# A change to a kernel

A Trainium2 kernel in raw Bass. Each change is traced through the code before it is run; then its result is given, and at the end why.

## The inputs

From the reference program:

~~~python
kernel_name = 'mk_seq_postln_d2_jaxref_r8_93d863'
~~~

The reference program's inputs, by name, type and shape:

~~~text
L0_attn_x: float32 [16, 512, 128]
L0_attn_Wq: float32 [128, 128]
L0_attn_Wk: float32 [128, 128]
L0_attn_Wv: float32 [256, 128]
L0_attn_Wg: float32 [256, 128]
L0_attn_Wo: float32 [128, 256]
L0_attn_g_norm_w: float32 [64]
L0_ffn_router_kernel_DE: float32 [128, 8]
L0_ffn_kernel_gating_EDF: float32 [8, 128, 256]
L0_ffn_kernel_up_EDF: float32 [8, 128, 256]
L0_ffn_kernel_down_EFD: float32 [8, 256, 128]
L1_attn_Wq: float32 [8, 16, 16]
L1_attn_Wk: float32 [8, 16, 16]
L1_attn_Wv: float32 [8, 16, 16]
L1_attn_W1: float32 [128, 128]
L1_attn_W2: float32 [128, 128]
L1_attn_gn_w: float32 [128]
L1_attn_gn_b: float32 [128]
L1_ffn_Wg: float32 [128, 8]
L1_ffn_W1: float32 [8, 128, 512]
L1_ffn_W3: float32 [8, 128, 512]
L1_ffn_W2: float32 [8, 512, 128]
~~~

## The kernel

This version passes the check below. Parts that the changes do not touch are left out, as marked.

~~~python
import concourse.bass as bass
from concourse import mybir
from contextlib import ExitStack
P = 128
SEQS, T, D = 16, 512, 128
CH = T // P
TILES = SEQS * CH
TOKENS = SEQS * T
E, TOPK = 8, 2
ROWS = 256
STEPS = TOKENS * TOPK // ROWS + E - 1
EARLY = 11
SURE = (EARLY * T * TOPK - E * (ROWS - 1) + ROWS - 1) // ROWS
EARLY_STEPS = EARLY * T * TOPK // ROWS + E - 1
REGION = TOKENS + ROWS
WIDE = D + 2
# ... lines 17 to 26 left out
U32 = mybir.dt.uint32
# ... lines 28 to 31 left out
    def __init__(self, n, half, odd, quarter=None, slot=None):
        self.n, self.half, self.odd, self.quarter, self.slot = n, half, odd, quarter, slot
# ... lines 34 to 41 left out
def wait_count(eng, sem, n):
    if isinstance(n, int) and n <= 0:
        return
    eng.wait_ge(sem, n)
class Chain:
# ... lines 47 to 49 left out
        self.eng, self.t, self.k = eng, t, 0
    def link(self, ins):
        self.k += 1
        ins.then_inc(self.sem, 1)
        self.eng.wait_ge(self.sem, self.t.n * self.per + self.k)
# ... lines 55 to 57 left out
def run_steps(eng, first, last, count, lags, body, between=(), unroll=2):
# ... lines 59 to 69 left out
def build(nc, x, x_T, w_proj, wo, gnorm, rope, router0, gate0, up0, down0,
# ... lines 71 to 78 left out
    with whole:
# ... lines 80 to 89 left out
        xres = keep("xres", [P, TILES, D])
        top_l = keep("top_l", [P, SEQS, TOPK * CH])
        logits = keep("logits", [P, TILES, E])
        w_top = keep("w_top", [P, SEQS, TOPK * CH])
        base = keep("base", [P, E])
        c_steps = keep("c_steps", [1, STEPS])
        c_place = keep("c_place", [P, TOPK, TILES])
# ... lines 97 to 112 left out
        sent_sems = [[whole.enter_context(nc.semaphore(f"sent{l}{i}")) for i in range(2)] for l in range(2)]
# ... lines 114 to 132 left out
        def wait_apart(eng, at=4):
            if eng is nc.gpsimd:
                return nc.gpsimd.tensor_tensor(mark[:, at:at + 1], c_half[0:1, 0:1], c_half[0:1, 0:1], ALU.add)
            return nc.vector.memset(mark[:, at:at + 1], 0.0)
        class InverseRoot:
            ROUNDS = 3
            LINKS = 2 + 3 * ROUNDS
            def __init__(self, name, sb, sem, n):
                self.half = sb(name + "_half", [P, n])
# ... lines 142 to 145 left out
            def compute(self, dve, v, t):
                L = self.chain.link
                self.chain.start(dve, t)
                nc.vector.tensor_scalar(self.half[:], v[:], -0.5, None, ALU.mult)
# ... lines 150 to 152 left out
                for _ in range(self.ROUNDS):
                    L(nc.vector.tensor_tensor(self.sq[:], self.y[:], self.y[:], ALU.mult))
                    L(nc.vector.tensor_tensor(self.sq[:], self.sq[:], self.half[:], ALU.mult))
# ... lines 156 to 158 left out
        class Norm:
# ... lines 160 to 188 left out
            def apply(self, act, r, to, t, done):
                act.wait_ge(self.inv, t.n + 1)
                for c in range(CH):
                    last = nc.scalar.activation(to[:, c, :], r[:, c, :], ACT.Identity, bias=self.bias[t.odd][:, c:c + 1],
                                                scale=self.rstd[t.odd][:, c:c + 1])
                last.then_inc(done, 1)
        class CenteredNorm:
# ... lines 196 to 221 left out
            def apply(self, act, r, to, t, done):
                act.wait_ge(self.inv, t.n + 1)
                for c in range(CH):
                    last = nc.scalar.activation(to[:, c, :], r[:, c, :], ACT.Copy, scale=self.rstd[t.odd][:, c:c + 1])
                last.then_inc(done, 1)
        class Router:
            def __init__(self, name, sb, sem, w_router, keep_logits):
                self.w, self.keep_logits = w_router, keep_logits
                self.dif = [sb(f"{name}_dif{i}", [P, CH]) for i in range(2)]
                self.th = [sb(f"{name}_th{i}", [P, CH]) for i in range(2)]
# ... lines 232 to 237 left out
                self.mi = sb(name + "_mi", [P, CH, 8], U32)
                self.ix = sb(name + "_ix", [P, TOPK, CH])
                self.pick = sb(name + "_pick", [P, TOPK * CH, E])
                self.picked = sb(name + "_picked", [P, CH, E], BF16)
                self.rows = sb(name + "_rows", [P, CH, E])
                self.rowk = sb(name + "_rowk", [P, TOPK * CH, E])
                self.dst = sb(name + "_dst", [P, TOPK * CH])
                self.idx = [sb(f"{name}_idx{i}", [P, TOPK * CH], U32) for i in range(2)]
# ... lines 246 to 251 left out
                self.ranks_mm = sem(name + "_ranks_mm")
                self.idx_there = sem(name + "_idx_there")
                self.x = [[sb(f"{name}_x{k}{i}", [P, CH, WIDE]) for i in range(2)] for k in range(TOPK)]
# ... lines 255 to 260 stand in the diff
                last.then_inc(self.tp, 1)
            def logits_mm(self, pe, bank, t):
                pe.wait_ge(self.xT_there, t.n + 1)
                wait_count(pe, self.idx_there, t.n)
# ... lines 265 to 268 left out
            def choose(self, dve, lg, t):
# ... lines 270 to 272 left out
                if self.keep_logits:
                    nc.vector.tensor_copy(logits[:, bass.ds(t.n * CH, CH), :], lg)
# ... lines 275 to 283 left out
                if self.keep_logits:
                    nc.vector.tensor_copy(top_l[:, bass.ds(t.n, 1), :].rearrange("p o (k c) -> p (o k) c", k=TOPK),
                                          self.mx[:, :, 0:TOPK].rearrange("p c k -> p k c"))
# ... lines 287 to 290 left out
                ch.link(nc.vector.tensor_copy(self.ix[:], self.mi[:, :, 0:TOPK].rearrange("p c k -> p k c")))
                ch.link(nc.vector.tensor_tensor(
                    self.pick[:], c_iota[:].unsqueeze(1).to_broadcast([P, TOPK * CH, E]),
                    self.ix[:].rearrange("p k c -> p (k c)").unsqueeze(2).to_broadcast([P, TOPK * CH, E]),
# ... lines 295 to 312 left out
            def rows_of(self, dve, bank, t):
# ... lines 314 to 319 left out
                nc.vector.tensor_tensor(base[:], bank[:, CH * E:CH * E + E], base[:], ALU.add)
                for k in range(TOPK):
                    last = nc.vector.tensor_tensor(self.rowk[:, k * CH:(k + 1) * CH, :],
                                                   self.pick[:, k * CH:(k + 1) * CH, :], self.rows[:], ALU.mult)
# ... lines 324 to 330 stand in the diff
                        nc.gpsimd.memset(self.x[k][i][:, :, D + 1:WIDE], 0.0).then_inc(self.cleared, 1)
                pool.wait_ge(self.cleared, 2 * TOPK)
            def tanh_of(self, act, t):
                act.wait_ge(self.dif_there, t.n + 1)
# ... lines 335 to 355 stand in the diff
                    pool.wait_ge(self.copied, t.n + 1)
                    pool.wait_ge(self.places, TOPK * t.n + TOPK)
                if pace:
                    pool.wait_ge(pace, count)
                if q == 0 or pace:
                    wait_apart(pool, 5 + 2 * q + t.odd)
# ... lines 362 to 369 stand in the diff
                self.cnt_i, self.til_i = sb("t_cnt_i", [P, E], I32), sb("t_til_i", [P, E], I32)
                self.free_i = sb("t_free_i", [1, E], I32)
                self.past, self.past_n = sb("t_past", [1, STEPS, E]), sb("t_past_n", [1, STEPS, E])
                self.ex, self.exc, self.before, self.rowf = (
                    sb("t_" + n, [1, STEPS]) for n in ("ex", "exc", "before", "rowf"))
                self.free, self.filled = sem("t_free"), sem("t_filled")
                self.chain = Chain(sem("t_chain"))
            def fill(self, sp):
                sp.dma_start(scattered[E * REGION:, :], spare[E * ROWS:, :]).then_inc(self.filled, 16)
                sp.wait_ge(self.free, 1)
                for e in range(E):
                    row = sp.value_load(self.free_i[0:1, e:e + 1], min_val=0, max_val=E * REGION - ROWS)
                    sp.dma_start(scattered[bass.ds(row, ROWS), :], spare[e * ROWS:(e + 1) * ROWS, :]
# ... lines 383 to 422 left out
        SCATTERS = 16 * TOPK * CH
        def retention0():
            ph = ExitStack()
            with ph:
                def sb(name, shape, dt=F32):
                    return ph.enter_context(nc.sbuf_tensor("a_" + name, shape, dt))
# ... lines 429 to 461 left out
                norm = Norm("n", sb, sem)
# ... lines 463 to 466 left out
                T0, T1, U, O = psum[0:4]
# ... lines 468 to 494 left out
                consts = [(c_causal, causal), (c_iota, iota_e), (c_region, region0), (c_steps, iota_s), (c_place, place)]
                @block.sync
                def _(sp):
                    def load(t):
                        wait_count(sp, x_there, t.n - 1)
                        sp.dma_start(xT[t.odd][:], x_T[bass.ds(t.n, 1)].rearrange("b d t -> d (b t)")
                                     ).then_inc(s_x[t.odd], 16)
                    def body(ts):
# ... lines 503 to 505 left out
                        if isinstance(ts[0].n, int) and ts[0].n == 0:
# ... lines 507 to 513 left out
                        if isinstance(ts[0].n, int) and 1 <= ts[0].n <= 4:
                            q = ts[0].n - 1
                            sp.dma_start(xres[:, q * 16:(q + 1) * 16, :],
                                         x_seq[:, q * 4:(q + 1) * 4].rearrange("p b c d -> p (b c) d")
                                         ).then_inc(s_xr, 16)
                        if isinstance(ts[0].n, int) and 2 <= ts[0].n < 2 + E:
# ... lines 520 to 523 left out
                def _(pool):
# ... lines 525 to 531 left out
                    def body(ts):
                        z, _, b, c, d, e, f = ts
                        if f and not (isinstance(f.n, int) and f.n >= SEQS - 5):
# ... lines 535 to 557 left out
                    for i in range(2):
                        pool.wait_ge(router.sent[i], SCATTERS * SEQS // 2)
                @block.scalar
                def _(act):
                    def turned_logits(d):
                        act.wait_ge(lgT_mm, d.n + 1)
                        wait_count(act, router.lg_mm, d.n)
                        nc.scalar.copy(lgT[:], T1[:, 0:P]).then_inc(lgT_there, 1)
                    def body(ts):
# ... lines 567 to 571 left out
                        if z:
                            act.wait_ge(s_x[z.odd], z.half * 16 + 16)
                            wait_count(act, g_mm, z.n - 1)
                            nc.scalar.copy(x_hi[z.odd][:], xT[z.odd][:]).then_inc(x_hi_there, 1)
                        if c and not b:
                            act.wait_ge(ogT_mm, c.n + 1)
                            nc.scalar.copy(ogT[:], TT).then_inc(ogT_ev, 1)
                        if d:
                            wait_count(act, router.sent[d.odd], SCATTERS * d.half)
                            wait_count(act, x1_kept, d.n - 1)
                            norm.apply(act, r, x1[d.odd][:, :, 0:D], d, x1_there)
                        if a:
                            act.wait_ge(v_mm, a.n + 1)
                            nc.scalar.copy(v[a.odd][:], B01.rearrange("p b (c n) -> p (b c) n", c=2)).then_inc(v_ev, 1)
# ... lines 586 to 590 left out
                        if d:
                            act.wait_ge(router.tp, d.n + 1)
                            nc.scalar.copy(router.xT[:], T0).then_inc(router.xT_there, 1)
# ... lines 594 to 596 left out
                            nc.scalar.copy(xres[:, bass.ds(d.n * CH, CH), :], x1[d.odd][:, :, 0:D]).then_inc(x1_kept, 1)
# ... lines 598 to 605 left out
                        if c and b:
                            act.wait_ge(ogT_mm, c.n + 1)
                            nc.scalar.copy(ogT[:], TT).then_inc(ogT_ev, 1)
# ... lines 609 to 614 left out
                    nc.scalar.copy(w_hi[:], w_raw[:]).then_inc(w_hi_there, 1)
                    run_steps(act, last, last, SEQS, lags, body)
                @block.vector
                def _(dve):
# ... lines 619 to 651 left out
                    def body(ts):
# ... lines 653 to 659 left out
                        if d:
# ... lines 661 to 664 left out
                            nc.vector.tensor_tensor(r[:], T0.rearrange("p (c d) -> p c d", c=CH),
                                                    xres[:, bass.ds(d.n * CH, CH), :], ALU.add).then_inc(r_there, 1)
# ... lines 667 to 710 left out
                def _(pe):
# ... lines 712 to 767 left out
                    def body(ts):
# ... lines 769 to 804 left out
                        if b:
                            pe.wait_ge(kt_ev, b.n + 1)
                            if e:
                                pe.wait_ge(router.idx_there, e.n + 1)
# ... lines 809 to 838 left out
                        if d:
                            pe.wait_ge(lgT_there, d.n + 1)
                            wait_count(pe, router.idx_there, d.n)
# ... lines 842 to 849 left out
        def experts(layer):
# ... lines 851 to 854 left out
            with ph:
                def sb(name, shape, dt=F32):
                    return ph.enter_context(nc.sbuf_tensor(f"e{layer}_" + name, shape, dt))
# ... lines 858 to 860 left out
                idx = [sb(f"idx{i}", [P, ROWS // P], U32) for i in range(4)]
# ... lines 862 to 883 left out
                at_there, idx_there, wt_there = sem("at_there"), sem("idx_there"), sem("wt_there")
                wt = sb("wt", [P, STEPS, ROWS // P])
                s_lx, s_ex, s_dif, s_th = sem("lx"), sem("ex_there"), sem("dif"), sem("th")
# ... lines 887 to 909 left out
                def _(pool):
                    def body(ts):
                        d = ts[0]
                        if d:
                            pool.wait_ge(idx_there, d.n + 1)
# ... lines 915 to 917 left out
                            for i in range(ROWS // P):
                                nc.gpsimd.indirect_dma_start(
                                    out=expert_out, out_offset=bass.IndirectOffsetOnAxis(
                                        ap=idx[d.slot][:, i:i + 1], axis=0),
                                    in_=ysb[d.slot][:, i, :], in_offset=None).then_inc(st[d.slot], 16)
# ... lines 923 to 926 left out
                def _(act):
                    def body(ts):
                        _, b, c = ts[:3]
                        if b:
# ... lines 931 to 935 left out
                            nc.scalar.copy(x_hi[b.slot][:], TP[b.odd][:, 0:ROWS]).then_inc(x_hi_there, 1)
# ... lines 937 to 944 left out
                        if d:
# ... lines 946 to 948 left out
                            nc.scalar.copy(idx[d.slot][:], at[:, bass.ds(d.n, 1), :].rearrange("p o r -> p (o r)")).then_inc(idx_there, 1)
                            if layer:
                                act.wait_ge(wt_there, d.n + 1)
                                for i in range(ROWS // P):
                                    last_i = nc.scalar.activation(
                                        ysb[d.slot][:, i, :], YB[d.odd][:, i * D:(i + 1) * D], ACT.Copy,
                                        scale=wt[:, bass.ds(d.n, 1), i:i + 1].rearrange("p o i -> p (o i)"))
                                last_i.then_inc(y_there, 1)
                            else:
                                nc.scalar.copy(ysb[d.slot][:], YB[d.odd][:, 0:ROWS].rearrange("p (r d) -> p r d", d=D)
# ... lines 959 to 972 left out
                def _(dve):
# ... lines 974 to 995 left out
                    def body(ts):
                        _, b, c, _ = ts
                        if b:
                            e = dve.value_load(t_ex[0:1, bass.ds(b.n, 1)], min_val=0, max_val=E - 1)
                            dve.wait_ge(ld[b.slot], b.quarter * 16 + 16)
                            nc.vector.tensor_copy(at[:, bass.ds(b.n, 1), :].rearrange("p o r -> p (o r)"), xg[b.slot][:, :, D:D + 1].rearrange("p r o -> p (r o)")
                                                  ).then_inc(at_there, 1)
                            if layer:
                                nc.vector.tensor_copy(wt[:, bass.ds(b.n, 1), :].rearrange("p o r -> p (o r)"),
                                                      xg[b.slot][:, :, D + 1:WIDE].rearrange("p r o -> p (r o)")
                                                      ).then_inc(wt_there, 1)
                            dve.wait_ge(w_hi_there, b.n + 1)
                            nc.vector.tensor_tensor(
                                w_lo[b.slot][:], w_gu[:, bass.ds(e, 1), :, 0:F].rearrange("p o g f -> p (o g) f"),
# ... lines 1010 to 1022 left out
                def _(pe):
                    pe.wait_ge((s_wx0, s_wx1)[layer], 16 * 3 * E)
                    def body(ts):
# ... lines 1026 to 1045 left out
                        if d:
                            e = pe.value_load(t_ex[0:1, bass.ds(d.n, 1)], min_val=0, max_val=E - 1)
                            pe.wait_ge(h_there, PAIRS * d.n + PAIRS)
                            wait_count(pe, y_there, d.n - 1)
                            for i in range(ROWS // P):
                                for f in range(FC):
                                    mm = nc.tensor.matmul(YB[d.odd][:, i * D:(i + 1) * D],
                                                          h[d.slot][:, f, i * P:(i + 1) * P],
                                                          w_dn[:, bass.ds(e, 1), f, :].rearrange("p o d -> p (o d)"),
# ... lines 1055 to 1057 left out
        class Combine:
            def __init__(self, sb, sem, slots):
                self.slots = slots
                self.wt = [sb(f"cw{i}", [P, TOPK * CH]) for i in range(slots)]
                self.y = [sb(f"cy{i}", [P, TOPK * CH, D]) for i in range(slots)]
                self.r = [sb(f"cr{i}", [P, CH, D]) for i in range(slots)]
                self.norm = CenteredNorm("cn", sb, sem)
# ... lines 1065 to 1070 left out
            def round(self, t):
                return t.quarter if self.slots == 4 else t.half
            def weights(self, dve, t):
                wait_count(dve, self.used, t.n + 1 - self.slots)
                nc.vector.tensor_copy(self.wt[self.slot(t)][:],
                                      w_top[:, bass.ds(t.n, 1), :].rearrange("p o n -> p (o n)")
                                      ).then_inc(self.wt_there, 1)
            def load(self, sp, t):
                wait_count(sp, self.used, t.n + 1 - self.slots)
                for k in range(TOPK):
                    sp.dma_start(self.y[self.slot(t)][:, k * CH:(k + 1) * CH, :],
                                 results[:, bass.ds(t.n + k * SEQS, 1)].rearrange("p o c d -> p (o c) d")
                                 ).then_inc(self.got[self.slot(t)], 16)
            def wait_loaded(self, eng, t):
                eng.wait_ge(self.got[self.slot(t)], 16 * TOPK * self.round(t) + 16 * TOPK)
                eng.wait_ge(self.wt_there, t.n + 1)
            def sum(self, dve, t):
# ... lines 1088 to 1090 left out
                for c in range(CH):
                    last = nc.vector.scalar_tensor_tensor(
                        r[:, c, :], y[:, c, :], w[:, c:c + 1],
                        xres[:, bass.ds(t.n * CH + c, 1), :].rearrange("p o d -> p (o d)"), ALU.mult, ALU.add)
# ... lines 1095 to 1097 left out
            def add_second(self, dve, t):
                self.sum_second(dve, t)
                self.norm.statistics(dve, self.r[self.slot(t)], t)
# ... lines 1101 to 1107 left out
        class SplitTables:
            def __init__(self, sb, over, sem):
                def row(name, n, dt=F32):
                    return sb("t_" + name, [1, n], dt)
                self.one = sb("t_one", [P, 2 * E])
                self.cnt, self.ful, self.cum, self.top_, self.bot = (sb("t_" + n, [P, E]) for n in ("cnt", "ful", "cum", "top", "bot"))
                self.cnt_i, self.ful_i = sb("t_cnt_i", [P, E], I32), sb("t_ful_i", [P, E], I32)
                self.done = sb("t_done", [P, E])
# ... lines 1116 to 1122 stand in the diff
                self.chain = Chain(sem("t_chain"))
            def spare_tiles(self, sp):
                sp.dma_start(scattered[E * REGION:, :], spare[E * ROWS:, :]).then_inc(self.filled, 16)
            def fill(self, sp):
                sp.wait_ge(self.free, 1)
                for e in range(E):
                    row = sp.value_load(self.free_i[0:1, e:e + 1], min_val=0, max_val=E * REGION - ROWS)
                    sp.dma_start(scattered[bass.ds(row, ROWS), :], spare[e * ROWS:(e + 1) * ROWS, :]
# ... lines 1131 to 1138 left out
            def first(self, dve):
                L = self.chain.link
                self.chain.start(dve, Turn(0, 0, 0))
                k = slice(0, SURE)
# ... lines 1143 to 1149 left out
                nc.vector.tensor_tensor(past, c_steps[:, k].unsqueeze(2).to_broadcast([1, SURE, E]),
                                        cum[0:1, :].unsqueeze(1).to_broadcast([1, SURE, E]), ALU.is_ge)
                L(nc.vector.tensor_scalar(self.done[:], self.done[:], float(SURE), 0.0, ALU.add, ALU.max))
                nc.vector.tensor_tensor(self.done[:], self.done[:], ful[:], ALU.min)
                nc.vector.tensor_reduce(ex, past, AX.X, ALU.add)
                L(nc.vector.tensor_tensor(past_n, past, ful[0:1, :].unsqueeze(1).to_broadcast([1, SURE, E]), ALU.mult))
# ... lines 1156 to 1175 left out
            def second_steps(self):
                n = STEPS - SURE
                past, past_n = (a[:].rearrange("o (s e) -> o s e", e=2 * E) for a in (self.past2, self.past2_n))
                return n, slice(SURE, STEPS), past, past_n
# ... lines 1180 to 1196 left out
        def second_layer():
            ph = ExitStack()
            with ph:
                places = dict(early_places)
                def sb(name, shape, dt=F32):
                    places[name] = (nc.sbuf_base + 31) // 32 * 32
                    return ph.enter_context(nc.sbuf_tensor("b_" + name, shape, dt))
                def over(name, shape, where, dt=F32, skip=0):
                    return nc.alloc_sbuf_tensor_at(name, shape, dt, offset=places[where] + skip)
# ... lines 1206 to 1220 left out
                S = sb("S", [P, CH - 1, P])
# ... lines 1222 to 1226 left out
                sgT = [sb(f"sgT{i}", [P, T]) for i in range(2)]
                oT = sb("oT", [P, T])
                r = sb("r", [P, CH, D])
# ... lines 1230 to 1236 stand in the diff
                B = psum[4:8]
                LG, RK = U[:, 384:384 + CH * E], U[:, 416:416 + CH * E + E]
                VB = O[:, 0:CH * H1]
# ... lines 1240 to 1242 left out
                idx = [sb(f"e_idx{i}", [P, ROWS // P], U32) for i in range(4)]
                xg = [sb(f"e_xg{i}", [P, ROWS // P, WIDE]) for i in range(4)]
                x_hi = [sb(f"e_x_hi{i}", [P, ROWS], F32R) for i in range(RING)]
                x_lo = [sb("e_x_lo0", [P, ROWS], F32R), over("e_x_lo1", [P, ROWS], "wq", F32R), over("e_x_lo2", [P, ROWS], "wvT", F32R)]
                w_hi = [over(f"e_w_hi{i}", [P, 2, F1], on, F32R) for i, on in enumerate(("cy0", "cr0", "tq"))]
                w_lo = [over(f"e_w_lo{i}", [P, 2, F1], on, F32R) for i, on in enumerate(("cy1", "xb0", "qx0"))]
                sgl = [over(f"e_sgl{i}", [P, 2, ROWS], on) for i, on in enumerate(("cn_sq", "xT0"))]
                h = [over(f"e_h{i}", [P, FC, ROWS], on, skip=at_) for i, (on, at_) in enumerate((("sT0", 0), ("sT0", 4096), ("sT1", 0)))]
                ysb = [over(f"e_ysb{i}", [P, ROWS // P, D], "sT1", skip=4096 + 1024 * i) for i in range(4)]
                y4 = [over(f"f_y{i}", [P, TOPK * CH, D], on) for i, on in enumerate(("qr0", "kT0", "qx1", "sgT0"))]
                r4 = [over(f"f_r{i}", [P, CH, D], on) for i, on in enumerate(("oc", "osq", "yb", "oT"))]
                x4 = [over(f"f_x{i}", [P, CH, D], on) for i, on in enumerate(("r", "r_xT", "xT1", "n_sq"))]
# ... lines 1255 to 1270 left out
                y_mm, r_there, x3_there, x3_kept = sem("y_mm"), sem("r_there"), sem("x3_there"), sem("x3_kept")
# ... lines 1272 to 1310 left out
                def _(sp):
                    def load_tile(n):
                        if n == 0:
                            sp.wait_ge(tables.there, 2)
                            sp.wait_ge(router.sent[0], SCATTERS * ((EARLY + 1) // 2))
                            sp.wait_ge(router.sent[1], SCATTERS * (EARLY // 2))
                        if n == SURE:
                            sp.wait_ge(tables.there, 4)
                            sp.wait_ge(tables.filled, 16 * (E + 1))
                            for i in range(2):
                                sp.wait_ge(router.sent[i], SCATTERS * SEQS // 2)
                        wait_count(sp, e_x_ev, n - 3)
                        row = sp.value_load(t_row[0:1, n:n + 1], min_val=0, max_val=E * REGION + (SPARE - E - 1) * ROWS)
                        sp.dma_start(xg[n % 4][:], scattered[bass.ds(row, ROWS), :].rearrange("(p r) d -> p r d", p=P)
                                     ).then_inc(e_ld[n % 4], 16)
                    def load_results(g):
                        a = f_turns(g)[0]
                        if a:
# ... lines 1329 to 1333 left out
                            for k in range(TOPK):
                                sp.dma_start(y4[a.slot][:, k * CH:(k + 1) * CH, :],
                                             results[:, bass.ds(a.n + k * SEQS, 1)].rearrange("p o c d -> p (o c) d")
# ... lines 1337 to 1354 left out
                def _(pool):
                    for i in range(2):
                        nc.gpsimd.memset(vz[i][:], 0.0).then_inc(zero_there, 1)
                    norm.set_up(pool)
                    comb.norm.set_up(pool)
                    f_norm.set_up(pool)
                    def unit(u):
                        n = u - 5
                        if 0 <= n < STEPS:
                            pool.wait_ge(e_idx_there, n + 1)
                            pool.wait_ge(e_y_there, n + 1)
                            for i in range(ROWS // P):
                                nc.gpsimd.indirect_dma_start(
                                    out=expert_out, out_offset=bass.IndirectOffsetOnAxis(
                                        ap=idx[n % 4][:, i:i + 1], axis=0),
                                    in_=ysb[n % 4][:, i, :], in_offset=None).then_inc(e_st[n % 4], 16)
                    def paced(y, a, b, c1, c2, d, e):
                        if e:
                            router.scatter_pair(pool, e, 0)
                            if d:
                                router.scatter_pair(pool, e, 1, router.lg_mm, d.n + 1)
                            else:
                                router.scatter_pair(pool, e, 1)
                            if b:
                                router.scatter_pair(pool, e, 2, sT_there, 4 * b.n + 4)
                            else:
                                router.scatter_pair(pool, e, 2)
                        if y:
                            comb.norm.power(pool, y)
                        if c2:
                            norm.power(pool, c2)
                        if e:
                            if c1:
                                router.scatter_pair(pool, e, 3, ex_mm, c1.n + 1)
                            else:
                                router.scatter_pair(pool, e, 3)
                    def step(s, fill):
                        _, y, a, b, c1, c2, d, e = turns(s, lags + [7])
                        if y or a or b:
# ... lines 1394 to 1406 stand in the diff
                            fill(3)
                        if d:
                            router.put_places(pool, d)
# ... lines 1410 to 1427 left out
                    for i in range(2):
                        pool.wait_ge(router.sent[i], SCATTERS * SEQS // 2)
# ... lines 1430 to 1432 left out
                def _(act):
                    act.wait_ge(wv_mm, 1)
                    nc.scalar.copy(w_v[:], B[0][:, 0:P]).then_inc(wv_there, 1)
                    act.wait_ge(w2_mm, 1)
                    nc.scalar.copy(w_2[:], B[1][:, 0:P]).then_inc(w2_there, 1)
                    nc.scalar.activation(w_2g[:], B[1][:, 0:P], ACT.Copy, scale=g_w[:, 0:1]).then_inc(w2_there, 1)
                    act.wait_ge(gb_mm, 1)
                    nc.scalar.copy(gb_hi[:], B[2][0:1, 0:D]).then_inc(gb_hi_there, 1)
                    act.wait_ge(zero_there, 2)
                    def unit(u):
                        b, c, d = u, u - 2, u - 5
                        if b < STEPS:
# ... lines 1445 to 1451 left out
                            if b == SURE:
# ... lines 1453 to 1455 left out
                            nc.scalar.copy(w_hi[b % RING][:], w_gu[:, bass.ds(e, 1), :, :].rearrange(
                                "p o g f -> p (o g) f")).then_inc(e_w_hi_there, 1)
                            act.wait_ge(e_x_mm, b + 1)
                            nc.scalar.copy(x_hi[b % RING][:], tp_bank(b)[:, 0:ROWS]).then_inc(e_x_hi_there, 1)
# ... lines 1460 to 1467 left out
                        if 0 <= d < STEPS:
# ... lines 1469 to 1471 left out
                            nc.scalar.copy(idx[d % 4][:], at[:, d:d + 1, :].rearrange("p o r -> p (o r)")).then_inc(e_idx_there, 1)
# ... lines 1473 to 1490 left out
                    def step(s, fill):
                        _, y, a, b, c1, c2, d = turns(s)
                        if c2 and not b:
                            norm.squares(act, r, c2, r_there)
                            fill(1)
                        if d:
                            act.wait_ge(router.tp, d.n + 1)
                            nc.scalar.copy(router.xT[:], T0[:, :]).then_inc(router.xT_there, 1)
                        if a:
                            act.wait_ge(xT_mm, a.n + 1)
                            nc.scalar.copy(xT[a.odd][:], T0[:, :]).then_inc(xT_ev, 1)
# ... lines 1502 to 1508 stand in the diff
                        if 0 <= s - CENTRING - 1 < E:
                            centre_weights(s - CENTRING - 1)
                        if b:
                            act.wait_ge(g_mm, b.n + 1)
# ... lines 1513 to 1521 stand in the diff
                            act.wait_ge(root.chain.sem, InverseRoot.LINKS * c1.n + InverseRoot.LINKS)
                            wait_count(act, ex_mm, c1.n)
                            nc.scalar.copy(yb[:].rearrange("p (n d) -> p n d", d=DH1),
                                           root.y[:].unsqueeze(2).to_broadcast([P, CH * H1, DH1])).then_inc(yb_there, 1)
                        if y:
                            comb.norm.squares(act, comb.r[y.odd], y, comb.used)
                        if c2 and b:
                            norm.squares(act, r, c2, r_there)
                        if a:
# ... lines 1531 to 1537 left out
                            nc.scalar.copy(vz[a.odd][:].rearrange("p c g k d -> p (c g) k d")[:, :, 0:3:2, :],
                                           B[2][:].rearrange("p (n k d) -> p n k d", k=2, d=DH1)).then_inc(v_ev, 1)
                            act.wait_ge(kt_mm, a.n + 1)
                            nc.scalar.copy(kt[:], B[3][:, 0:(CH - 1) * P].rearrange("p (c k) -> p c k", c=CH - 1)
                                           ).then_inc(kt_ev, 1)
                        if b:
# ... lines 1544 to 1548 left out
                            wait_count(act, oT_there, b.n)
                            nc.scalar.copy(oc[:], O[:, :]).then_inc(oc_there, 1)
                        else:
                            fill(3)
# ... lines 1553 to 1561 stand in the diff
                            comb.norm.apply(act, comb.r[y.odd], xb[y.odd], y, x2_there)
                        fill(4)
                    def closing(g):
                        _, _, c, d, f = f_turns(g)
# ... lines 1566 to 1574 left out
                        if f:
                            act.wait_ge(f_front_there, f.n + 1)
                            act.wait_ge(f_back_there, f.n + 1)
                            act.dma_start(out_seq[:, bass.ds(f.n, 1)].rearrange("p b c d -> p (b c) d"),
# ... lines 1579 to 1595 left out
                def _(dve):
                    def masked_scores(b, half):
                        dve.wait_ge(sc_mm, 2 * b.n + half + 1)
                        for g in range(2):
                            nc.vector.tensor_tensor(
                                sT[half][:, 2 * g:2 * g + 2, :, :].rearrange("p g n t -> p (g n) t"),
                                pairs[2 + g].rearrange("p g (n t) -> p (g n) t", n=4),
                                c_causal[:].unsqueeze(1).to_broadcast([P, 8, P]), ALU.mult).then_inc(sT_there, 1)
                    def residual(c2):
                        dve.wait_ge(y_mm, c2.n + 1)
                        dve.wait_ge(x2_kept, c2.n + 1)
                        wait_count(dve, x3_there, c2.n)
                        nc.vector.tensor_tensor(r[:], T0[:].rearrange("p (c d) -> p c d", c=CH),
                                                xres[:, bass.ds(c2.n * CH, CH), :], ALU.add).then_inc(r_there, 1)
                    def unit(u):
                        b, c = u, u - 2
                        if b < STEPS:
# ... lines 1613 to 1619 left out
                            if b == SURE:
# ... lines 1621 to 1625 left out
                            nc.vector.tensor_copy(wt[:, b:b + 1, :].rearrange("p o r -> p (o r)"),
                                                  xg[b % 4][:, :, D + 1:WIDE].rearrange("p r o -> p (r o)")
                                                  ).then_inc(e_wt_there, 1)
                            dve.wait_ge(e_w_hi_there, b + 1)
                            nc.vector.tensor_tensor(
                                w_lo[b % RING][:], w_gu[:, bass.ds(e, 1), :, :].rearrange("p o g f -> p (o g) f"),
# ... lines 1632 to 1690 left out
                    def closing(g):
                        _, b, _, d, _ = f_turns(g)
                        if b:
                            dve.wait_ge(f_got[b.slot], 16 * TOPK * b.quarter + 16 * TOPK)
                            wait_count(dve, f_front_there, b.n - 3)
                            nc.vector.tensor_tensor(r4[b.slot][:], y4[b.slot][:, 0:CH, :], xres[:, bass.ds(b.n * CH, CH), :],
# ... lines 1697 to 1734 left out
                def _(pe):
# ... lines 1736 to 1742 left out
                    def scores(b, half):
                        for cc in range(2):
                            c = 2 * half + cc
# ... lines 1746 to 1771 left out
                    def project_out(c2):
                        pe.wait_ge(oT_there, c2.n + 1)
                        pe.wait_ge(sg_there, c2.n + 1)
                        nc.tensor.matmul(T0[:].rearrange("p (c d) -> p c d", c=CH), ones_r[:],
                                         gb_hi[:].unsqueeze(1).to_broadcast([1, CH, D]), start=True, stop=False,
                                         skip_group_check=True)
                        nc.tensor.matmul(T0[:].rearrange("p (c d) -> p c d", c=CH), ones_r[:],
                                         gb_lo[:].unsqueeze(1).to_broadcast([1, CH, D]), start=False, stop=False,
                                         skip_group_check=True)
                        for i in range(CH):
                            nc.tensor.matmul(T0[:, i * D:(i + 1) * D], sgT[c2.odd][:, i * P:(i + 1) * P], w_2[:],
                                             start=False, stop=False, skip_group_check=True)
                            mm = nc.tensor.matmul(T0[:, i * D:(i + 1) * D], oT[:, i * P:(i + 1) * P], w_2g[:],
                                                  start=False, stop=True, skip_group_check=True)
                        mm.then_inc(y_mm, 1)
                    def unit(u):
# ... lines 1788 to 1800 left out
                        if 0 <= c < STEPS:
                            if c == ALONE:
                                pe.wait_ge(router.idx_there, SEQS)
# ... lines 1804 to 1817 left out
                        if 0 <= d < STEPS:
# ... lines 1819 to 1825 left out
                            if d == SURE:
# ... lines 1827 to 1830 left out
                            for i in range(ROWS // P):
                                for f in range(FC):
                                    mm = nc.tensor.matmul(y_bank(d)[:, i * D:(i + 1) * D],
                                                          h[d % RING][:, f, i * P:(i + 1) * P],
                                                          w_dn[:, bass.ds(e, 1), f, :].rearrange("p o d -> p (o d)"),
                                                          start=(f == 0), stop=(f == FC - 1))
                            mm.then_inc(e_y_mm, 1)
                    def step(s, fill):
                        _, _, a, b, c1, c2, d = turns(s)
                        if b:
# ... lines 1841 to 1848 left out
                            wait_count(pe, router.idx_there, b.n - 3)
# ... lines 1850 to 1852 left out
                            wait_count(pe, r_there, c2.n)
                            project_out(c2)
                            fill(1)
                            pe.wait_ge(r_there, c2.n + 1)
# ... lines 1857 to 1863 stand in the diff
                            for i in range(CH):
                                mm = nc.tensor.matmul(VB[:, i * H1:(i + 1) * H1], osq[:, i * P:(i + 1) * P], m_head[:],
                                                      start=True, stop=True)
                            mm.then_inc(var_mm, 1)
                        if not b:
                            fill(2)
                        if a:
# ... lines 1871 to 1876 left out
                            for j in range(CH):
                                mm = nc.tensor.transpose(T0[:, j * P:(j + 1) * P], xb[a.odd][:, j, :], c_ident[:])
# ... lines 1879 to 1959 left out
def constants():
# ... lines 1961 to 1965 left out
    half = DK0 // 2
# ... lines 1967 to 1969 left out
    cos = np.cos(ang).T[j % half]
    sin = np.sin(ang).T[j % half] * np.where(j < half, -1.0, 1.0)[:, None]
# ... lines 1972 to 1991 left out
    place = np.arange(TOPK)[None, :, None] * TOKENS + tile // CH * T + hd[:, None, None] * CH + tile % CH
    spare = np.zeros((SPARE * ROWS, WIDE))
    spare[:, D] = RESULTS + np.arange(SPARE * ROWS)
    ins |= {"place": place, "spare": spare}
# ... lines 1996 to 2039 left out
~~~

## The check

Each version is built for the chip and then run in the instruction-level simulator with its race detector on. The run must end, and the outputs must be finite and agree with the reference within bounds. A version can fail by a data race, a semaphore race, a deadlock, NaN or inf, wrong values, a read of memory that it has not written, or a refusal by the build. The simulator fills memory that was never written with NaN and refuses most reads of bytes that still belong to an earlier tile.

## Change 1, to the kernel above

~~~diff
--- before.py
+++ after.py
@@ -255,6 +255,14 @@
                 self.places = sem(name + "_places")
                 self.copied = sem(name + "_copied")
                 self.sent = sent_sems[0 if keep_logits else 1]
+                self.late = {}
+            def rows_at(self, t):
+                return self.late[t.n][TOPK] if isinstance(t.n, int) and t.n in self.late else self.idx[t.odd]
+            def copy_of(self, k, t):
+                return self.late[t.n][k] if isinstance(t.n, int) and t.n in self.late else self.x[k][t.odd]
+            def wait_free(self, eng, t):
+                if not isinstance(t.n, int) or t.n not in self.late:
+                    wait_count(eng, self.sent[t.odd], SCATTERS * t.half)
             def transposes(self, pe, bank, xb, t):
                 for c in range(CH):
                     last = nc.tensor.transpose(bank[:, c * P:(c + 1) * P], xb[:, c, :], c_ident[:])
@@ -324,7 +332,7 @@
                 ch.link(last)
                 ch.link(nc.vector.tensor_reduce(self.dst[:], self.rowk[:], AX.X, ALU.add))
                 ch.end()
-                nc.vector.tensor_copy(self.idx[t.odd][:], self.dst[:]).then_inc(self.idx_there, 1)
+                nc.vector.tensor_copy(self.rows_at(t)[:], self.dst[:]).then_inc(self.idx_there, 1)
             def clear_weights(self, pool):
                 for k in range(TOPK):
                     for i in range(2):
@@ -335,21 +343,21 @@
                 wait_count(act, self.places, TOPK * (t.n - 1))
                 nc.scalar.activation(self.th[t.odd][:], self.dif[t.odd][:], ACT.Tanh, scale=0.5).then_inc(self.th_there, 1)
             def put_places(self, pool, t):
-                wait_count(pool, self.sent[t.odd], SCATTERS * t.half)
+                self.wait_free(pool, t)
                 if not self.keep_logits:
                     pool.wait_ge(self.th_there, t.n + 1)
                     wait_apart(pool, t.odd)
                 for k in range(TOPK):
-                    place = nc.gpsimd.tensor_copy(self.x[k][t.odd][:, :, D:D + 1].rearrange("p c o -> p (c o)"),
+                    place = nc.gpsimd.tensor_copy(self.copy_of(k, t)[:, :, D:D + 1].rearrange("p c o -> p (c o)"),
                                                   c_place[:, k:k + 1, bass.ds(t.n * CH, CH)].rearrange("p o c -> p (o c)"))
                     if not self.keep_logits:
                         place = nc.gpsimd.tensor_scalar(
-                            self.x[k][t.odd][:, :, D + 1:WIDE].rearrange("p c o -> p (c o)"), self.th[t.odd][:],
+                            self.copy_of(k, t)[:, :, D + 1:WIDE].rearrange("p c o -> p (c o)"), self.th[t.odd][:],
                             (0.5, -0.5)[k], 0.5, ALU.mult, ALU.add)
                     place.then_inc(self.places, 1)
             def copy_rows(self, act, t, there):
                 act.wait_ge(there, t.n + 1)
-                nc.scalar.copy(self.x[1][t.odd][:, :, 0:D], self.x[0][t.odd][:, :, 0:D]).then_inc(self.copied, 1)
+                nc.scalar.copy(self.copy_of(1, t)[:, :, 0:D], self.copy_of(0, t)[:, :, 0:D]).then_inc(self.copied, 1)
             def scatter_pair(self, pool, t, q, pace=None, count=0):
                 if q == 0:
                     pool.wait_ge(self.idx_there, t.n + 1)
@@ -362,8 +370,8 @@
                 for j in (2 * q, 2 * q + 1):
                     nc.gpsimd.indirect_dma_start(
                         out=scattered[0:E * REGION, :],
-                        out_offset=bass.IndirectOffsetOnAxis(ap=self.idx[t.odd][:, j:j + 1], axis=0),
-                        in_=self.x[j // CH][t.odd][:, j % CH, :], in_offset=None).then_inc(self.sent[t.odd], 16)
+                        out_offset=bass.IndirectOffsetOnAxis(ap=self.rows_at(t)[:, j:j + 1], axis=0),
+                        in_=self.copy_of(j // CH, t)[:, j % CH, :], in_offset=None).then_inc(self.sent[t.odd], 16)
         class Tiles:
             def __init__(self, sb, sem):
                 self.cnt, self.til, self.one, self.cum = (sb("t_" + n, [P, E]) for n in ("cnt", "til", "one", "cum"))
@@ -1116,7 +1124,7 @@
                 self.n2, self.cum2, self.first2, self.w2 = (sb("t_" + n, [P, 2 * E]) for n in ("n2", "cum2", "first2", "w2"))
                 self.free_i = row("free_i", E, I32)
                 self.past, self.past_n = (over("t_" + n, [1, SURE * E], "cy0", skip=2048 * i) for i, n in enumerate(("past", "past_n")))
-                self.past2, self.past2_n = (over("t_" + n, [1, (STEPS - SURE) * 2 * E], "qr0", skip=2304 * i)
+                self.past2, self.past2_n = (over("t_" + n, [1, (STEPS - SURE) * 2 * E], "sgT0", skip=2176 * i)
                                             for i, n in enumerate(("past2", "past2_n")))
                 self.ex, self.exc, self.before, self.rowf = (row(n, STEPS) for n in ("ex", "exc", "before", "rowf"))
                 self.free, self.filled, self.there = sem("t_free"), sem("t_filled"), sem("t_there")
@@ -1230,7 +1238,10 @@
                 comb = Combine(sb, sem, 2)
                 norm = CenteredNorm("n", sb, sem)
                 router = Router("r", sb, sem, w_r, False)
-                x3 = router.x[0]
+                router.late = {14: [over("x14", [P, CH, WIDE], "qr0"), over("x14c", [P, CH, WIDE], "vz0"),
+                                    sb("idx14", [P, TOPK * CH], U32)],
+                               15: [over("x15", [P, CH, WIDE], "kT0"), over("x15c", [P, CH, WIDE], "vz1"),
+                                    sb("idx15", [P, TOPK * CH], U32)]}
                 tables = SplitTables(sb, over, sem)
                 mean_w = sb("mean_w", [P, E, F1 // P])
                 T0, T1, U, O = psum[0:4]
@@ -1394,13 +1405,10 @@
                             paced(y, a, b, c1, c2, d, e)
                             fill(1)
                         else:
-                            for q in range(2):
-                                if e:
-                                    router.scatter_pair(pool, e, q)
                             if c2:
                                 norm.power(pool, c2)
                             fill(1)
-                            for q in range(2, 4):
+                            for q in range(4):
                                 if e:
                                     router.scatter_pair(pool, e, q)
                             fill(2)
@@ -1502,7 +1510,7 @@
                             nc.scalar.copy(xres[:, bass.ds(a.n * CH, CH), :], xb[a.odd][:]).then_inc(x2_kept, 1)
                         if d:
                             act.wait_ge(x3_there, d.n + 1)
-                            nc.scalar.copy(xres[:, bass.ds(d.n * CH, CH), :], x3[d.odd][:, :, 0:D]).then_inc(x3_kept, 1)
+                            nc.scalar.copy(xres[:, bass.ds(d.n * CH, CH), :], router.copy_of(0, d)[:, :, 0:D]).then_inc(x3_kept, 1)
                             router.copy_rows(act, d, x3_there)
                         if 0 <= s - CENTRING < E:
                             sum_weights(s - CENTRING)
@@ -1513,9 +1521,9 @@
                             wait_count(act, y_mm, b.n - 1)
                             nc.scalar.activation(sgT[b.odd][:], T1[:, :], ACT.Silu).then_inc(sg_there, 1)
                         if c2 and not b:
-                            wait_count(act, router.sent[c2.odd], SCATTERS * c2.half)
+                            router.wait_free(act, c2)
                             wait_count(act, x3_kept, c2.n - 1)
-                            norm.apply(act, r, x3[c2.odd][:, :, 0:D], c2, x3_there)
+                            norm.apply(act, r, router.copy_of(0, c2)[:, :, 0:D], c2, x3_there)
                         if not b:
                             fill(2)
                         if c1:
@@ -1553,9 +1561,9 @@
                         if d:
                             router.tanh_of(act, d)
                         if c2 and b:
-                            wait_count(act, router.sent[c2.odd], SCATTERS * c2.half)
+                            router.wait_free(act, c2)
                             wait_count(act, x3_kept, c2.n - 1)
-                            norm.apply(act, r, x3[c2.odd][:, :, 0:D], c2, x3_there)
+                            norm.apply(act, r, router.copy_of(0, c2)[:, :, 0:D], c2, x3_there)
                         if y:
                             wait_count(act, xT_mm, y.n - 1)
                             wait_count(act, x2_kept, y.n - 1)
@@ -1857,7 +1865,7 @@
                         if d:
                             pe.wait_ge(x3_there, d.n + 1)
                             wait_count(pe, r_there, d.n + 1)
-                            router.transposes(pe, T0, x3[d.odd][:, :, 0:D], d)
+                            router.transposes(pe, T0, router.copy_of(0, d)[:, :, 0:D], d)
                         if c1:
                             pe.wait_ge(sq_there, c1.n + 1)
                             pe.wait_ge(oc_there, c1.n + 1)
~~~

### Trace

1. The hunks, in order.
 - Router gains `late`, `rows_at`, `copy_of`, `wait_free`. Tiles in `late` use their own row table and row copies, and skip the `sent[t.odd]` wait.
 - `rows_of` writes `rows_at(t)`. `put_places`, `copy_rows` and `scatter_pair` go through the helpers.
 - `past2`/`past2_n` move from "qr0" (step 2304) to "sgT0" (step 2176).
 - `x3` goes. `router.late` holds tiles 14 (over qr0, vz0) and 15 (over kT0, vz1), plus two new [P,8] U32 tables.
 - Pool's non-paced branch issues all four scatter pairs after `norm.power` and `fill(1)`.
 - ACT and PE uses of `x3` become `copy_of(0, ..)`, and both ACT waits before `norm.apply` become `wait_free`.

2. Layer 0. `late` is `{}`, so `t.n in self.late` is false for every integer, and the `isinstance` guard covers loop registers. `wait_free` then issues the same `wait_count(eng, self.sent[t.odd], SCATTERS * t.half)`. Buffers and counts are unchanged.

3. Sizes. One copy is 4·130·4 = 2080 bytes. A [P, 512] fp32 tile is 2048 bytes, so if qr0 has that shape x14 reaches 32 bytes into its neighbour, probably qr1; likewise x15 past kT0. The declarations are left out. Tile 15's attention reads the odd-slot buffers, so the tail matters. vz holds 16 groups of at least three 16-wide blocks, seen in `[:, :, 0:3:2, :]`, hence at least 3072 bytes, and 2080 fits.

4. Can PE still read qr, kT or vz when ACT writes x14? `lags` is left out. The order of `turns` and the appended 7 suggest b at 3, c1 at 4, c2 at 5, d at 6, e at 7. Then c2 = 14 falls at s = 19, and b = 15 was at s = 18. ACT's `norm.apply(.., c2, ..)` waits for the norm's inverse root, derived from `r`. That `r` comes from `residual`, which has `dve.wait_ge(y_mm, c2.n + 1)`. PE raises y_mm to 15 in `project_out(14)`, issued after the scores and value products of b = 15. The Trainium skill's tensor-engine page states that MATMULs start and complete in program order, so y_mm = 15 means the earlier reads of qr1, kT1 and vz1 are over. Tile 15 at s = 20 follows the same way with y_mm = 16.

5. Pool writes columns D and D+1 of the late copies in `put_places`, and for these tiles the sent wait is absent. `pool.wait_ge(self.th_there, t.n + 1)` remains, since layer 1 has `keep_logits` False. th_there = 15 descends from tile 14's logits on PE, behind the transposes of x14 and everything in step 4. ACT's columns 0:D are disjoint from Pool's. `copy_rows(14)` into vz0 comes on ACT after `act.wait_ge(x3_there, 15)`, which is later still.

6. First writes before reads. A tile's scatters read columns 0:130 of both copies. Columns 0:128 of copy 0 come from `norm.apply`, those of copy 1 from `copy_rows`, column 128 from the place copy, and column 129 from the `tensor_scalar`. `scatter_pair` waits for `copied` at t+1, `places` at 2t+2 and `idx_there` at t+1. idx14 is written by the same `tensor_copy` that increments `idx_there`. No byte is left to hold NaN or old attention data.

7. Semaphore `sent`: SCATTERS = 16·2·4 = 128. Tile 14's increments can now mix with tile 12's. Which printed waits can tell? SP waits for 128·6 = 768 on sent[0]. Tile 12 (half 6) itself waits for 768 before reusing the buffer, so tiles 12 and 14 add nothing until tiles 0 to 10 are complete. On sent[1] SP waits for 640, and tile 11 (half 5) waits for 640. The final waits are 128·8 = 1024, the full sum. The threshold 896 served only tiles 14 and 15 in the printed code, and those waits are gone. If `rows_of` keeps a hidden wait on 896, it no longer protects anything needed, since the row table is private.

8. Scattered rows in DRAM: tiles 12 and 14 may be in flight together. Ranks give each token a distinct row, and tiles of opposite parity, as well as the eight scatters within one tile, were already unordered against each other. The target expression is unchanged.

9. Pool's reordering: does `fill(1)` before pairs 0 and 1 close a cycle? Pairs 2 and 3 already stood after `fill(1)`, so an expert unit there that needed the whole of tile e would have hung before. `norm.power(c2)` now precedes pairs 0 and 1. It needs tile c2's statistics. ACT's sent wait before applying tile 14 or 15 is gone, and this branch starts when b is gone, that is at c2 ≥ 14 under the step 4 lags. Tile 13 is applied at s = 18, in the paced branch. Its wait is for sent[1] ≥ 768, which tile 11, scattered in that same step, satisfies as before. If DVE waits for tile 12's scatter before ranking tile 14, Pool issues that one at s = 19 while the ranking falls at s = 20 or later. No cycle appears.

10. Tables. STEPS = 64 + 7 = 71. SURE = (11264 − 2040 + 255)//256 = 37. The rest is 34 steps, 34·16·4 = 2176 bytes, which matches the new step exactly. The two arrays take 4352 bytes from sgT0: sgT0, sgT1 and 256 bytes of oT, declared next. The second table needs counts of all 16 tiles, so it follows logits of tile 15 and thus `project_out(15)`, the last reader of sgT and oT. In the closing, y4[3] lies on sgT0 and r4[3] on oT; results are loaded only after steps from SURE on, which SP loads after `tables.there` 4.

11. Other overlays while x14 and x15 live. y4[0] on qr0 and y4[1] on kT0 are loaded in the closing. SP waited for 1024 on both sent semaphores at `n == SURE`, so the scatters have finished reading. Expert rings sit on cy, cr, tq, xb, qx0, cn_sq, xT0, sT, wq and wvT. Could w_hi on tq spill into qr0? past2 formerly lived on qr0 for 4480 bytes while the rings ran, which speaks against it. For kT0 and vz the neighbours are in lines left out, so nothing is claimed against them.

12. Space and names. The new tables are 32 bytes each, so growth is small. `copy_of(..)[:, :, 0:D]` has the shape `x3` had, and the GpSimd operands are in SBUF. The vz0 and qr0 keys must be in `places` before the router; the declarations are not visible. `tables` still follows sgT.

13. Weighing: no printed line yields a fault. The riskiest access is `norm.apply` writing x14 over qr0 and 24 bytes beyond; it is closed by `dve.wait_ge(y_mm, c2.n + 1)` with PE's in-order completion. What remains is the unseen neighbourhood of kT0 and vz, where a race would be the failure. The forecast is a pass.

Verdict before the run: it passes the check (chance of passing: 80 in 100).

### Result

The version passed the check. It also gave the right result on a Trainium2 chip.

## Why change 1 passed

A near version failed with a data race:

~~~text
RaceCondition: Single-core race (core 0)
WRITE(b_r_idx0) without proper synchronization with prior op READ(b_r_idx0) that updates sent10 to 784, but this WRITE only waited on sent10 >= 768.
Prior Instruction I-15554 :  PL DMACopy out=[dt.float32@scattered_set:[[130, 67584], [1, 130]]] in=[dt.float32@b_r_x00_set:[[520, 128], [1, 130]], dt.uint32@b_r_idx0_set:[[8, 128], [1, 1]], R[Pool_last_index_15552]] queue=qPoolDynamic mode=Copy oob_is_err=True cce_op=AluOpType.bypass single_packet=False ant_dge_precooked=False  update:S[sent10]+=16
[cut]
~~~

From that version to this one:

~~~diff
--- before.py
+++ after.py
@@ -257,4 +257,6 @@
                 self.sent = sent_sems[0 if keep_logits else 1]
                 self.late = {}
+            def rows_at(self, t):
+                return self.late[t.n][TOPK] if isinstance(t.n, int) and t.n in self.late else self.idx[t.odd]
             def copy_of(self, k, t):
                 return self.late[t.n][k] if isinstance(t.n, int) and t.n in self.late else self.x[k][t.odd]
@@ -331,5 +333,5 @@
                 ch.link(nc.vector.tensor_reduce(self.dst[:], self.rowk[:], AX.X, ALU.add))
                 ch.end()
-                nc.vector.tensor_copy(self.idx[t.odd][:], self.dst[:]).then_inc(self.idx_there, 1)
+                nc.vector.tensor_copy(self.rows_at(t)[:], self.dst[:]).then_inc(self.idx_there, 1)
             def clear_weights(self, pool):
                 for k in range(TOPK):
@@ -369,5 +371,5 @@
                     nc.gpsimd.indirect_dma_start(
                         out=scattered[0:E * REGION, :],
-                        out_offset=bass.IndirectOffsetOnAxis(ap=self.idx[t.odd][:, j:j + 1], axis=0),
+                        out_offset=bass.IndirectOffsetOnAxis(ap=self.rows_at(t)[:, j:j + 1], axis=0),
                         in_=self.copy_of(j // CH, t)[:, j % CH, :], in_offset=None).then_inc(self.sent[t.odd], 16)
         class Tiles:
@@ -1237,6 +1239,8 @@
                 norm = CenteredNorm("n", sb, sem)
                 router = Router("r", sb, sem, w_r, False)
-                router.late = {14: [over("x14", [P, CH, WIDE], "qr0"), over("x14c", [P, CH, WIDE], "vz0")],
-                               15: [over("x15", [P, CH, WIDE], "kT0"), over("x15c", [P, CH, WIDE], "vz1")]}
+                router.late = {14: [over("x14", [P, CH, WIDE], "qr0"), over("x14c", [P, CH, WIDE], "vz0"),
+                                    sb("idx14", [P, TOPK * CH], U32)],
+                               15: [over("x15", [P, CH, WIDE], "kT0"), over("x15c", [P, CH, WIDE], "vz1"),
+                                    sb("idx15", [P, TOPK * CH], U32)]}
                 tables = SplitTables(sb, over, sem)
                 mean_w = sb("mean_w", [P, E, F1 // P])
~~~

The place that could break most easily is the row table. A late tile skips `wait_count(eng, self.sent[t.odd], SCATTERS * t.half)` on both ACT and Pool. For tile 14 that wait was 128·7 = 896, every scatter of tiles 0 to 12 in the even slot. ACT made it before `norm.apply`, so through `x3_there`, the transposes and the logits it also ordered DVE's write of `idx[0]` in the kernel before the change. Private row copies replace the wait for the data, but not for the indices.

The near version shows the gap. Its `WRITE(b_r_idx0)` waited only on sent10 >= 768, the threshold of tile 12 (128·6). The prior Pool DMA I-15554 reads `b_r_idx0` and takes sent10 to 784, which is 768 + 16. So it is the first scatter of tile 12. The only later tile of that slot is 14, so the write is tile 14's `tensor_copy` in `rows_of`.

Here `rows_at(t)` sends that write to `idx14` or `idx15`, and `scatter_pair` takes its offsets from the same table. Each is written once, and `pool.wait_ge(self.idx_there, t.n + 1)` orders the write before its scatters. The message shows the deciding rule: an engine that overwrites bytes must be ordered after the DMAs that read them, for example by a wait for the last one's semaphore value.

The trace in hindsight. The forecast was right. Step 7 decided it: the 896 wait is gone, yet nothing needs it, "since the row table is private". It treated this as an aside, and step 13 ranked the x14 overlay as riskiest, while the near version failed on the index table. Steps 4 and 9 rested on guessed `lags` and on unseen DVE waits; the condition of Pool's branch, `if y or a or b:`, is printed. Steps 3, 11 and 12 left open the neighbours of qr0, kT0 and vz and their keys in `places`; the pass and the correct chip result settle those doubts for this version.

To carry over. When a wait before reusing a buffer is dropped because the data gets private copies, list every buffer that wait protected, offset tables read by indirect DMAs included, and check that each has its own copy or its own wait.
